# A change to a kernel

A Trainium2 kernel in raw Bass. Each change is traced through the code before it is run; then its result is given, and at the end why.

## The inputs

The reference program's inputs, by name, type and shape:

~~~text
x: float32 [4, 256, 256]
ctx_512: float32 [4, 256, 64]
g_xattn: float32 [1]
g_ffn: float32 [1]
L0_xattn_W0: float32 [8, 64, 32]
L0_xattn_a_self0: float32 [8, 32]
L0_xattn_a_neigh0: float32 [8, 32]
L0_xattn_b0: float32 [8, 32]
L0_xattn_W1: float32 [8, 256, 32]
L0_xattn_a_self1: float32 [8, 32]
L0_xattn_a_neigh1: float32 [8, 32]
L0_xattn_b1: float32 [8, 32]
L0_ffn_router_w: float32 [16, 256]
L0_ffn_router_bias: float32 [16]
L0_ffn_Wu: float32 [16, 256, 128]
L0_ffn_Wg: float32 [16, 256, 128]
L0_ffn_Wd: float32 [16, 128, 256]
L0_ffn_Su: float32 [1, 256, 256]
L0_ffn_Sg: float32 [1, 256, 256]
L0_ffn_Sd: float32 [1, 256, 256]
~~~

## The kernel

This version passes the check below. Parts that the changes do not touch are left out, as marked.

~~~python
from contextlib import ExitStack
import concourse.bass as bass
from concourse import mybir
F32 = mybir.dt.float32
F32R = mybir.dt.float32r
U32 = mybir.dt.uint32
ALU = mybir.AluOpType
ACT = mybir.ActivationFunctionType
AX = mybir.AxisListType
P = 128
HEADS, F_OUT = 8, 32
# ... lines 12 to 22 stand in the diff
LO_ROW = 32
UNITS = ((0, 0), (1, 0), (2, 0), (0, 1), (3, 0), (1, 1), (2, 1), (3, 1))
MASK_SLOT = {-1: 0, 0: 1, 1: 2, 2: 3}
SLOT = {u: k for k, u in enumerate(UNITS)}
GROUPS = 4
def flamingo_block(nc, x, ctx_t, gates, w0, w1, a_self, a_neigh, b0, b1, router_t, router_bias,
                   wu, wg, su, sg, wd, sd, out):
    B, N, D = x.shape
    T = N // P
    C = D // P
    HF = HEADS * F_OUT
    HO = F_OUT + 1
    F_IN = ctx_t.shape[1]
    LAYERS = 2
    NU = len(UNITS)
    x_view = x.rearrange("g (t p) d -> g p t d", p=P)
    out_view = out.rearrange("g (t p) d -> g p t d", p=P)
    with ExitStack() as ctx:
        def sb(name, shape, dt=F32):
            return ctx.enter_context(nc.sbuf_tensor(name, shape, dt))
        def psum(name, shape):
            return ctx.enter_context(nc.psum_tensor(name, shape, F32))
# ... lines 45 to 59 stand in the diff
        a_bc = [[sb(f"a{i}_{n}", [P, HF]) for n in ("self", "neigh")] for i in range(LAYERS)]
        gate_raw = sb("gate_raw", [P, 2])
        gate = sb("gate", [P, 2])
        rt_raw = sb("rt_raw", [P, C, EXPERTS])
# ... lines 64 to 77 left out
        x_max = sb("x_max", [P, B, T])
        x_less = sb("x_less", [P, T, D])
# ... lines 80 to 97 stand in the diff
        z_pos = sb("z_pos", [P, T, HF])
        att = sb("att", [P, T, HF])
        h1_t = sb("h1_t", [P, 2, C, N])
# ... lines 101 to 103 left out
        x_hi = sb("x_hi", [P, B, C, N], F32R)
        x_lo = sb("x_lo", [P, B, C, N], F32R)
# ... lines 106 to 115 left out
        comb_rows = sb("comb_rows", [64, B, N], F32R)
        y_out = x_hat
# ... lines 118 to 129 stand in the diff
        gat_landed = [sem(f"gat{i}_landed") for i in range(LAYERS)]
        router_landed = sem("router_landed")
        up_landed = [sem(f"up_landed{i}") for i in range(STEPS // LOT)]
        down_landed = sem("down_landed")
        out_stored = sem("out_stored")
        pool_const, const_ready = sem("pool_const"), sem("const_ready")
        gate_ready, sel_ready, rt_ready = sem("gate_ready"), sem("sel_ready"), sem("rt_ready")
        gat_ready, masks_ready = sem("gat_ready"), sem("masks_ready")
        up_hi_ready, up_ready = sem("up_hi_ready"), sem("up_ready")
        dve_step, pool_step = sem("dve_step"), sem("pool_step")
# ... lines 140 to 150 stand in the diff
        xhat_ready, xhat_turned = sem("xhat_ready"), sem("xhat_turned")
        hi_ready, lo_ready = sem("hi_ready"), sem("lo_ready")
        logits_ready, rexp_in, rexp_out = sem("logits_ready"), sem("rexp_in"), sem("rexp_out")
        comb_ready, comb_turned, comb_rows_ready = (sem("comb_ready"), sem("comb_turned"),
                                                    sem("comb_rows_ready"))
        dve_ffn = sem("dve_ffn")
        up_done, comb_spread, tanh_done = sem("up_done"), sem("comb_spread"), sem("tanh_done")
        ug_read, hid_ready, down_done, y_ready = (sem("ug_read"), sem("hid_ready"),
                                                  sem("down_done"), sem("y_ready"))
# ... lines 160 to 162 left out
        def graph_after(k, layer):
            a, i = unit(k)
            return a if i == layer else None
        @block.sync
        def _(sp):
            def load_graph(a):
                sp.dma_start(x_res[:, a], x_view[a]).then_inc(x_landed[a], 16)
                sp.dma_start(xc_t[0:F_IN, a, :], ctx_t[a]).then_inc(ctx_landed[a], 16)
            load_graph(0)
            sp.dma_start(w_raw[0][0:F_IN], w0.rearrange("(c p) n -> p c n", p=F_IN)).then_inc(gat_landed[0], 16)
            sp.dma_start(a_bc[0][0][:], a_self[0].partition_broadcast(P)).then_inc(gat_landed[0], 16)
            sp.dma_start(a_bc[0][1][:], a_neigh[0].partition_broadcast(P)).then_inc(gat_landed[0], 16)
            sp.dma_start(w_raw[0][F_IN:F_IN + 1, 0, :], b0.partition_broadcast(1)).then_inc(gat_landed[0], 16)
            load_graph(1)
            sp.dma_start(gate_raw[:], gates.partition_broadcast(P)).then_inc(gates_landed, 16)
            load_graph(2)
# ... lines 179 to 185 stand in the diff
            for n, first in enumerate(range(0, STEPS, LOT)):
                if first >= RAW_SLOTS:
                    sp.wait_ge(up_ready, first - RAW_SLOTS + LOT)
                for k, (routed, shared) in enumerate(((wu, su), (wg, sg))):
# ... lines 190 to 202 left out
            sp.wait_ge(out_stored, 16 * B)
        @block.gpsimd
        def _(pool):
            steps = [0]
            def link(ins):
                ins.then_inc(pool_step, 1)
                steps[0] += 1
                pool.wait_ge(pool_step, steps[0])
            pool.memset(ident[:], 0.0).then_inc(pool_const, 1)
# ... lines 212 to 228 stand in the diff
                if a:
                    pool.wait_ge(mask_ready, a)
                for t in range(T):
                    pool.tensor_scalar(x_less[:, t], x_res[:, a, t], x_max[:, a, t:t + 1], None, ALU.subtract)
# ... lines 233 to 236 left out
            def less_gate(a):
                if a == 0:
                    pool.wait_ge(gate_ready, 1)
                for t in range(T):
# ... lines 241 to 252 stand in the diff
            def split(e):
                pool.wait_ge(up_landed[e // LOT], 32 if (e // LOT + 1) * LOT <= EXPERTS else 64)
                raw = up_raw[:, e % RAW_SLOTS]
                pool.tensor_copy(up_hi[:, e], raw).then_inc(up_hi_ready, 1)
                pool.wait_ge(up_hi_ready, e + 1)
                pool.tensor_tensor(up_lo[:, e], raw, up_hi[:, e].bitcast(F32),
                                   ALU.subtract).then_inc(up_ready, 1)
            splits = iter(range(STEPS))
            for k in range(-1, NU + 1):
                if k in MASK_SLOT:
                    mask_scale(MASK_SLOT[k])
                if k + 1 < NU:
# ... lines 265 to 270 stand in the diff
                                                base=-off, pattern=[[-1, EXPERTS], [0, P]],
                                                channel_multiplier=1))
                    pool.tensor_copy(sel[:], sel_f).then_inc(sel_ready, 1)
                if graph_after(k - 1, 1) is not None:
                    norm_rstd(graph_after(k - 1, 1))
                if k >= 0:
                    for _ in range(3):
                        e = next(splits, None)
                        if e is not None:
                            split(e)
        @block.scalar
        def _(act):
# ... lines 283 to 315 stand in the diff
                    act.wait_ge(elu_sum, k)
                act.activation(z_exp[:], z[:], ACT.Exp)
                act.activation(z_pos[:], z[:], ACT.Relu).then_inc(elu_act, 1)
            def evict_h1(a):
# ... lines 320 to 326 stand in the diff
                if a:
                    act.wait_ge(mask_turned, a)
                for t in range(T):
                    last = act.activation(mask[:, t], x_less[:, t], ACT.Exp, scale=m_scale[:, a, t:t + 1])
# ... lines 331 to 365 stand in the diff
                if n >= 2:
                    act.wait_ge(ug_read, n - 1)
                act.activation(th[:, e % 2], ps_ug[e % UG_BANKS][:, 0, :], ACT.Tanh, scale=0.5
# ... lines 369 to 380 left out
        def _(dve):
            marks = [0, 0]
            def mark(ins):
                ins.then_inc(dve_step, 1)
                marks[0] += 1
            def settle():
                dve.wait_ge(dve_step, marks[0])
            def link(ins):
# ... lines 389 to 408 stand in the diff
                    K = F_IN
                mark(dve.memset(w_rows[i][:], 0.0))
                dve.wait_ge(gat_landed[i], 64)
                prod = w_prod[0:K, 0:c, :]
                for side, (a, factor) in enumerate(((a_bc[i][0], 1.0 - SLOPE), (a_bc[i][1], 1.0))):
# ... lines 414 to 417 left out
                    for cc in range(c):
                        to = w_rows[i][0:K, cc, side, :].rearrange("p (g q) -> p g q", g=GROUPS)[:, :, 0:8]
                        of = w_score[0:K, cc, :].rearrange("p (v g) -> p g v", v=2)
                        last = dve.tensor_scalar(to.rearrange("p g (v r) -> p g v r", v=2),
# ... lines 422 to 428 left out
            def moments(src, of_var, ready):
# ... lines 430 to 435 left out
                dve.tensor_scalar(of_var, meanvar[:, :, 1], EPS, None, ALU.add).then_inc(ready, 1)
            def mask_stats(a):
                dve.wait_ge(x_landed[a], 16)
                dve.tensor_reduce(x_max[:, a], x_res[:, a], AX.X, ALU.max).then_inc(x_max_ready, 1)
                moments(x_res[:, a], m_var[:, a], m_var_ready)
            def row_biases(k):
                dve.wait_ge(rows_ready, k + 1)
                if k == 0:
                    dve.wait_ge(masks_ready, 1)
# ... lines 445 to 473 stand in the diff
                dve.tensor_tensor(z[:].rearrange("p t (h o) -> p t h o", h=HEADS), pv[:, :, :, 0:F_OUT],
                                  inv_sum[:].unsqueeze(3).to_broadcast([P, T, HEADS, F_OUT]), ALU.mult
                                  ).then_inc(z_done, 1)
            def add_elu(k):
                a, i = UNITS[k]
                dve.wait_ge(elu_act, k + 1)
                turned = sum(1 for b, l in UNITS[:k] if l == 0)
                if turned:
                    dve.wait_ge(z_turned, turned)
                dve.scalar_tensor_tensor(att[:], z_exp[:], 1.0, z_pos[:], ALU.min, ALU.add).then_inc(elu_sum, 1)
                if i == 1:
                    dve.wait_ge(elu_sum, k + 1)
                    dve.wait_ge(xg_ready, a + 1)
                    dve.scalar_tensor_tensor(x_res[:, a], att[:], gate[:, 0:1], x_res[:, a],
                                             ALU.mult, ALU.add).then_inc(x2_ready, 1)
            def norm_stats(a):
                dve.wait_ge(x2_ready, a + 1)
                moments(x_res[:, a], n_var[:, a], n_var_ready)
            def hat(a):
# ... lines 493 to 495 left out
                for t in range(T):
                    last = dve.tensor_scalar(x_hat[:, t], x_res[:, a, t], meanvar[:, t, 0:1],
                                             n_rstd[:, a, t:t + 1], ALU.subtract, ALU.mult)
# ... lines 499 to 505 stand in the diff
                dve.wait_ge(router_landed, 32)
                link(dve.tensor_copy(rt_hi[:], rt_raw[:]))
                dve.tensor_tensor(rt_lo[:], rt_raw[:], rt_hi[:].bitcast(F32), ALU.subtract).then_inc(rt_ready, 1)
            def top_two_in(a):
                logits = ps_mix[:, 0:T * EXPERTS].rearrange("p (t e) -> p t e", t=T)
                dve.wait_ge(logits_ready, a + 1)
                mark(dve.tensor_reduce(logit_max[:], logits, AX.X, ALU.max))
                link(dve.tensor_tensor(biased[:], logits, rbias[:].unsqueeze(1).to_broadcast([P, T, EXPERTS]),
                                       ALU.add))
                dve.tensor_tensor(r_exp[:], logits, logit_max[:].unsqueeze(2).to_broadcast([P, T, EXPERTS]),
                                  ALU.subtract).then_inc(rexp_in, 1)
            def top_two(a):
                for t in range(T):
                    mark(dve.max(top8[:, t], biased[:, t]))
                settle()
                for t in range(T):
                    mark(dve.max_index(top_at[:, t], top8[:, t], biased[:, t]))
                settle()
                link(dve.tensor_copy(top_at_f[:], top_at[:]))
            def weigh(a):
# ... lines 526 to 538 left out
                dve.scalar_tensor_tensor(combine[:], picked[:], 0.5,
                                         r_inv[:].unsqueeze(2).to_broadcast([P, T, EXPERTS]),
                                         ALU.mult, ALU.mult).then_inc(comb_ready, 1)
            def combine_rows(a):
                dve.wait_ge(comb_turned, a + 1)
                rows = ps_mix[0:EXPERTS, 0:N]
                link(dve.tensor_copy(comb_rows[0:EXPERTS, a], rows))
                dve.tensor_tensor(comb_rows[LO_ROW:LO_ROW + EXPERTS, a], rows,
                                  comb_rows[0:EXPERTS, a].bitcast(F32), ALU.subtract
                                  ).then_inc(comb_rows_ready, 1)
# ... lines 549 to 576 stand in the diff
                dve.wait_ge(tanh_done, n + 1)
                dve.scalar_tensor_tensor(hid[:, e % 2], th[:, e % 2], 1.0, u, ALU.add, ALU.mult
# ... lines 579 to 583 left out
                if e < EXPERTS:
                    dve.tensor_tensor(hid[:, e % 2], hid[:, e % 2], gt, ALU.mult).then_inc(ug_read, 1)
# ... lines 586 to 592 left out
            def final(g):
                dve.wait_ge(down_done, STEPS * (g + 1))
                if g:
                    dve.wait_ge(out_stored, 16 * g)
# ... lines 597 to 606 stand in the diff
                for h in range(HEADS):
                    edge(k, h)
                    task(k, h)
            for g in range(B):
                for e in range(STEPS):
                    step(g, e)
                    if g == 0 and e < 2 * HEADS:
                        task(NU + e // HEADS, e % HEADS)
# ... lines 615 to 625 stand in the diff
                        last = pe.transpose(ps_mix[:, c * N + t * P:c * N + (t + 1) * P],
                                            src[:, t, c * P:(c + 1) * P], ident[:])
# ... lines 628 to 634 stand in the diff
                pe.wait_ge(gat_ready, i + 1)
                if i == 0:
                    pe.wait_ge(ctx_landed[a], 16)
# ... lines 638 to 644 stand in the diff
                        src = xc_t[:, a, :] if i == 0 else h1_t[:, a % 2, c, :]
                        last = pe.matmul(ps_rows[:, side], w_rows[i][:, c, side, :], src,
                                         start=(c == 0), stop=(c == chunks - 1))
                last.then_inc(rows_ready, 1)
# ... lines 649 to 707 stand in the diff
                    for j, (c, l, r) in enumerate(todo):
                        last = pe.matmul(ps_mix[:, t * EXPERTS:(t + 1) * EXPERTS], l[:, a, c, t * P:(t + 1) * P],
                                         r[:, c, :], start=(j == 0), stop=(j == len(todo) - 1))
# ... lines 711 to 717 stand in the diff
            def task(k, h):
                before, after = k - 1, k + 1
                gone, routed = graph_after(before, 1), graph_after(before - 1, 1)
# ... lines 721 to 738 stand in the diff
                    pe.wait_ge(up_ready, e + 1)
                if e == 0:
                    pe.wait_ge(lo_ready, g + 1)
                if n >= UG_BANKS:
                    pe.wait_ge(ug_read, n - UG_BANKS + 1)
                for k in range(2):
                    parts = [(up_hi, x_hi), (up_hi, x_lo), (up_lo, x_hi)]
                    todo = [(c, w, m) for c in range(C) for w, m in parts]
                    for j, (c, w, m) in enumerate(todo):
                        last = pe.matmul(ps_ug[e % UG_BANKS][:, k, :], w[:, e, k, c * P:(c + 1) * P],
                                         m[:, g, c, :], start=(j == 0), stop=(j == len(todo) - 1))
                last.then_inc(up_done, 1)
            def spread_combine(g, e):
# ... lines 752 to 757 left out
                for k in range(2):
                    last = pe.matmul(ps_comb[:, k, :], sel[:, e + k, :], comb_rows[:, g], start=True, stop=True)
                last.then_inc(comb_spread, 1)
            def down(g, e):
# ... lines 762 to 766 left out
                if e == 0:
                    if g:
# ... lines 769 to 793 stand in the diff
                        spread_combine(g, e)
# ... lines 795 to 842 left out
~~~

## The check

Each version is built for the chip and then run in the instruction-level simulator with its race detector on. The run must end, and the outputs must be finite and agree with the reference within bounds. A version can fail by a data race, a semaphore race, a deadlock, NaN or inf, wrong values, a read of memory that it has not written, or a refusal by the build. The simulator fills memory that was never written with NaN and refuses most reads of bytes that still belong to an earlier tile. The race detector takes semaphore waits and drains, with what follows from them, as order. Queue order serves between TensorE's matmuls and transposes, except in the row-tile case below; on another engine it does not order a compute instruction's write after an earlier compute instruction's read, whatever the distance. It also counts as data races, when nothing orders them, two engines on one PSUM bank and 32-partition quadrant, reads included; two matmuls from different row tiles of one tiling mode into one bank and quadrant; and two Pool instructions in which different Q7 cores both read or both write the same 16 partitions, the cores being counted from each operand's start partition. A wait on an engine's compute instruction covers its earlier compute instructions. Most reads of SBUF or PSUM bytes last written under another tensor's name are refused, padding included.

## Change 1, to the kernel above

~~~diff
--- before.py
+++ after.py
@@ -12,11 +12,12 @@
 SLOPE = 0.2
 MASK_SCALE = 1.0e10
 EPS = 1.0e-5
-HALF_ROOM = 38.0
+ROOM = 36.0
 OFF = 1.0e30
 EXPERTS, SHARED = 16, 2
 STEPS = EXPERTS + SHARED
 UG_BANKS = 3
+PAIRS = HEADS // 2
 LAG = 2
 LOT = 3
 RAW_SLOTS = 3
@@ -45,15 +46,20 @@
         def sem(name):
             return ctx.enter_context(nc.semaphore(name))
         ident = sb("ident", [P, P])
-        ones = sb("ones", [1, P])
-        pick = sb("pick", [P, HEADS])
+        pick = sb("pick", [P, 3, HEADS])
         sel = sb("sel", [64, EXPERTS, P], F32R)
         expert_id = sb("expert_id", [P, EXPERTS])
         minus_half = sb("minus_half", [P, T])
+        sel_row = sb("sel_row", [P, 2, P], F32R)
         r_mask = sb("r_mask", [P, 2])
-        b_mask = sb("b_mask", [P, 4])
+        kind = sb("kind", [P, 3])
+        of_half = sb("of_half", [P, 2])
+        t_scale = sb("t_scale", [P, 1])
+        t_room = sb("t_room", [P, 1])
+        of_s = sb("of_s", [P, 1])
+        of_top = sb("of_top", [P, 1])
         w_raw = [sb("w0_raw", [F_IN + 1, 1, HF]), sb("w1_raw", [P, C, HF])]
-        b1_row = sb("b1_row", [1, HF])
+        b1_bc = sb("b1_bc", [P, HF])
         w_rows = [sb("w0_rows", [F_IN + 1, 1, 2, P]), sb("w1_rows", [P, C, 2, P])]
         w_score = sb("w_score", [P, C, HEADS])
         w_prod = sb("w_prod", [P, C, HF])
@@ -80,18 +86,21 @@
         mask = sb("mask", [P, T, D])
         mask_t = sb("mask_t", [P, B, C, N])
         row_max = sb("row_max", [P, 2])
-        over = sb("over", [P, 1])
-        room = sb("room", [P, 1])
-        d_bias = sb("d_bias", [P, 1])
+        both = sb("both", [P, 1])
+        top = sb("top", [P, 1])
+        top_of = sb("top_of", [P, 1])
+        t_bias = sb("t_bias", [P, 1])
         r_bias = sb("r_bias", [P, 2])
-        b_bias = sb("b_bias", [P, 4])
-        rows_e = sb("rows_e", [P, 3, N])
-        rows_h = sb("rows_h", [P, 3, N], F32R)
-        rows_rb = sb("rows_rb", [P, 3, N], F32R)
-        rows_d = sb("rows_d", [P, N])
-        d_nat = sb("d_nat", [P, 2, C, HEADS])
+        rows_e = sb("rows_e", [P, N])
+        rows_h = sb("rows_h", [P, N], F32R)
+        rows_r = sb("rows_r", [P, 2, N], F32R)
+        rows_t = sb("rows_t", [P, N])
+        rows_q = sb("rows_q", [P, N])
+        t_nat = sb("t_nat", [P, 2, C, 3, HEADS])
+        feat_raw = sb("feat_raw", [P, C, HF])
         feat = sb("feat", [P, 2, C, HEADS, HO])
         prob = sb("prob", [P, 4, C, N])
+        pv_t = sb("pv_t", [P, PAIRS, N])
         inv_sum = sb("inv_sum", [P, T, HEADS])
         z = sb("z", [P, T, HF])
         z_exp = sb("z_exp", [P, T, HF])
@@ -118,12 +127,15 @@
         ffn_room = mask_t[:].rearrange("p a c n -> p (a c) n")
         hid, th, hid_out = ffn_room[:, 0:2], ffn_room[:, 2:4], ffn_room[:, 4:7]
         sel_f = down_w[0:64, 0:EXPERTS // 2].rearrange("p a (e q) -> p (a e) q", q=P)
-        ps_edge = [psum(f"ps_edge{i}", [P, 2, N]) for i in range(3)]
+        ps_edge = [psum(f"ps_edge{i}", [P, 2, N]) for i in range(2)]
         ps_rows = psum("ps_rows", [P, 2, N])
         ps_feat = psum("ps_feat", [P, C, HF])
-        ps_pv = psum("ps_pv", [P, T, 512])
-        ps_mix = psum("ps_mix", [P, 512])
-        ps_ug, ps_comb, ps_acc = ps_edge, ps_rows, ps_feat
+        ps_pv = psum("ps_pv", [P, PAIRS, N])
+        ps_nat = psum("ps_nat", [P, T, 512])
+        ps_mix = ps_nat[:, 0, :]
+        ps_ug = ps_edge + [ps_feat]
+        ps_comb = ps_rows
+        ps_acc = ps_pv[:, 0:T, :]
         x_landed = [sem(f"x{a}_landed") for a in range(B)]
         ctx_landed = [sem(f"ctx{a}_landed") for a in range(B)]
         gates_landed = sem("gates_landed")
@@ -140,11 +152,14 @@
         m_var_ready, x_max_ready, m_scale_ready = sem("m_var_ready"), sem("x_max_ready"), sem("m_scale_ready")
         mask_ready, mask_turned, mask_t_ready = sem("mask_ready"), sem("mask_turned"), sem("mask_t_ready")
         xg_ready = sem("xg_ready")
-        rows_ready, feat_ps, r_bias_ready, bias_ready = (sem("rows_ready"), sem("feat_ps"),
-                                                         sem("r_bias_ready"), sem("bias_ready"))
-        rows_exp, rb_ready, d_rows_ready = sem("rows_exp"), sem("rb_ready"), sem("d_rows_ready")
-        feat_ready, d_ps, d_ready = sem("feat_ready"), sem("d_ps"), sem("d_ready")
-        edge_ready, p_done, pv_done = sem("edge_ready"), sem("p_done"), sem("pv_done")
+        rows_ready, feat_ps, r_bias_ready, t_bias_ready = (sem("rows_ready"), sem("feat_ps"),
+                                                           sem("r_bias_ready"), sem("t_bias_ready"))
+        rows_exp, rows_r_ready, rows_t_ready = sem("rows_exp"), sem("rows_r_ready"), sem("rows_t_ready")
+        rows_q_ready, t_ps, t_nat_ready = sem("rows_q_ready"), sem("t_ps"), sem("t_nat_ready")
+        raw_ready, weight_ready, feat_ready = sem("raw_ready"), sem("weight_ready"), sem("feat_ready")
+        pv_zeroed, edge_ready, p_done, pv_done = (sem("pv_zeroed"), sem("edge_ready"), sem("p_done"),
+                                                  sem("pv_done"))
+        pv_out, pv_turned = sem("pv_out"), sem("pv_turned")
         z_done, elu_act, elu_sum, z_turned, h1_ready = (sem("z_done"), sem("elu_act"), sem("elu_sum"),
                                                         sem("z_turned"), sem("h1_ready"))
         x2_ready, n_var_ready, n_rstd_ready = sem("x2_ready"), sem("n_var_ready"), sem("n_rstd_ready")
@@ -179,7 +194,7 @@
             sp.dma_start(w_raw[1][:], w1.rearrange("(c p) n -> p c n", p=P)).then_inc(gat_landed[1], 16)
             sp.dma_start(a_bc[1][0][:], a_self[1].partition_broadcast(P)).then_inc(gat_landed[1], 16)
             sp.dma_start(a_bc[1][1][:], a_neigh[1].partition_broadcast(P)).then_inc(gat_landed[1], 16)
-            sp.dma_start(b1_row[:], b1.partition_broadcast(1)).then_inc(gat_landed[1], 16)
+            sp.dma_start(b1_bc[:], b1.partition_broadcast(P)).then_inc(gat_landed[1], 16)
             load_graph(3)
             sp.dma_start(rt_raw[:], router_t.rearrange("(c p) e -> p c e", p=P)).then_inc(router_landed, 16)
             sp.dma_start(rbias[:], router_bias.partition_broadcast(P)).then_inc(router_landed, 16)
@@ -212,17 +227,16 @@
             pool.memset(pick[:], 0.0).then_inc(pool_const, 1)
             pool.memset(sel_f, 0.0).then_inc(pool_const, 1)
             pool.memset(minus_half[:], -0.5).then_inc(const_ready, 1)
-            pool.memset(ones[:], 1.0).then_inc(const_ready, 1)
-            pool.memset(feat[:, :, :, :, F_OUT:HO], 1.0).then_inc(const_ready, 1)
             pool.memset(comb_rows[:].bitcast(F32), 0.0).then_inc(const_ready, 1)
             pool.wait_ge(pool_const, 3)
             pool.affine_select(out=ident[:], in_=ident[:], compare_op=ALU.not_equal, fill=1.0, base=0,
                                pattern=[[-1, P]], channel_multiplier=1).then_inc(const_ready, 1)
             pool.affine_select(out=pick[:], in_=pick[:], compare_op=ALU.not_equal, fill=1.0, base=0,
-                               pattern=[[-4, 2], [-32, GROUPS]], channel_multiplier=1).then_inc(const_ready, 1)
+                               pattern=[[-1, 3], [-4, 2], [-32, GROUPS]], channel_multiplier=1
+                               ).then_inc(const_ready, 1)
             pool.iota(expert_id[:], pattern=[[1, EXPERTS]], base=0, channel_multiplier=0,
                       allow_small_or_imprecise_dtypes=True).then_inc(const_ready, 1)
-            pool.wait_ge(const_ready, 8)
+            pool.wait_ge(const_ready, 6)
             def mask_scale(a):
                 pool.wait_ge(x_landed[a], 16)
                 pool.wait_ge(x_max_ready, a + 1)
@@ -241,12 +255,26 @@
                     last = pool.tensor_scalar(x_res[:, a, t], x_res[:, a, t], gate[:, 0:1], None, ALU.subtract)
                 last.then_inc(xg_ready, 1)
             def rows_split(k):
-                for r in range(3):
-                    pool.wait_ge(rows_exp, 3 * k + r + 1)
-                    if k and r == 0:
-                        pool.wait_ge(edge_ready, HEADS * k)
-                    pool.tensor_tensor(rows_rb[:, r], rows_e[:, r], rows_h[:, r].bitcast(F32), ALU.subtract
-                                       ).then_inc(rb_ready, 1)
+                pool.wait_ge(rows_exp, k + 1)
+                if k >= 2:
+                    pool.wait_ge(edge_ready, PAIRS * (k - 1))
+                pool.tensor_tensor(rows_r[:, k % 2], rows_e[:], rows_h[:].bitcast(F32), ALU.subtract
+                                   ).then_inc(rows_r_ready, 1)
+            def scale_features(k):
+                i = UNITS[k][1]
+                pool.wait_ge(raw_ready, k + 1)
+                raw = feat_raw[:].rearrange("p c (h o) -> p c h o", h=HEADS)
+                if i == 1:
+                    pool.wait_ge(gat_landed[1], 64)
+                    link(pool.tensor_tensor(feat_raw[:], feat_raw[:],
+                                            b1_bc[:].unsqueeze(1).to_broadcast([P, C, HF]), ALU.add))
+                pool.wait_ge(weight_ready, k + 1)
+                if k >= 2:
+                    pool.wait_ge(pv_done, PAIRS * (k - 1))
+                weight = feat[:, k % 2, :, :, F_OUT:HO]
+                pool.tensor_tensor(feat[:, k % 2, :, :, 0:F_OUT], raw,
+                                   weight.to_broadcast([P, C, HEADS, F_OUT]), ALU.mult
+                                   ).then_inc(feat_ready, 1)
             def norm_rstd(a):
                 pool.wait_ge(n_var_ready, a + 1)
                 pool.tensor_tensor(n_rstd[:, a], n_var[:, a], minus_half[:], ALU.pow).then_inc(n_rstd_ready, 1)
@@ -265,6 +293,8 @@
                     rows_split(k + 1)
                 if k in MASK_SLOT:
                     less_gate(MASK_SLOT[k])
+                if k + 1 < NU:
+                    scale_features(k + 1)
                 if k == -1:
                     for half, off in enumerate((0, LO_ROW)):
                         link(pool.affine_select(out=sel_f, in_=sel_f, compare_op=ALU.not_equal, fill=1.0,
@@ -283,33 +313,36 @@
             def row_exps(k):
                 act.wait_ge(r_bias_ready, k + 1)
                 if k:
-                    act.wait_ge(rb_ready, 3 * k)
-                act.activation(rows_e[:, 0], ps_rows[:, 0], ACT.Exp, bias=r_bias[:, 0:1])
-                act.activation(rows_h[:, 0], ps_rows[:, 0], ACT.Exp, bias=r_bias[:, 1:2]).then_inc(rows_exp, 1)
-                act.wait_ge(bias_ready, k + 1)
-                for v in range(2):
-                    act.activation(rows_e[:, 1 + v], ps_rows[:, 1], ACT.Exp, bias=b_bias[:, v:v + 1])
-                    act.activation(rows_h[:, 1 + v], ps_rows[:, 1], ACT.Exp, bias=b_bias[:, 2 + v:3 + v]
-                                   ).then_inc(rows_exp, 1)
+                    act.wait_ge(rows_r_ready, k)
+                act.activation(rows_e[:], ps_rows[:, 0], ACT.Exp, bias=r_bias[:, 0:1])
+                act.activation(rows_h[:], ps_rows[:, 0], ACT.Exp, bias=r_bias[:, 1:2]).then_inc(rows_exp, 1)
+                act.wait_ge(t_bias_ready, k + 1)
+                act.activation(rows_t[:], ps_rows[:, 1], ACT.Relu, bias=t_bias[:, 0:1], scale=t_scale[:, 0:1]
+                               ).then_inc(rows_t_ready, 1)
+                act.wait_ge(rows_t_ready, k + 1)
                 if k:
-                    act.wait_ge(d_ps, k)
-                act.activation(rows_d[:], ps_rows[:, 1], ACT.Exp, bias=d_bias[:, 0:1], scale=SLOPE
-                               ).then_inc(d_rows_ready, 1)
+                    act.wait_ge(t_ps, k)
+                act.activation(rows_q[:], rows_t[:], ACT.Exp, bias=t_room[:, 0:1], scale=-1.0
+                               ).then_inc(rows_q_ready, 1)
             def evict_features(k):
                 act.wait_ge(feat_ps, k + 1)
-                if k == 0:
-                    act.wait_ge(const_ready, 8)
-                if k >= 2:
-                    act.wait_ge(pv_done, HEADS * (k - 1))
-                act.activation(feat[:, k % 2, :, :, 0:F_OUT],
-                               ps_feat[:].rearrange("p c (h o) -> p c h o", h=HEADS), ACT.Copy
-                               ).then_inc(feat_ready, 1)
-            def evict_d(k):
-                act.wait_ge(d_ps, k + 1)
+                if k:
+                    act.wait_ge(feat_ready, k)
+                act.activation(feat_raw[:], ps_feat[:], ACT.Copy).then_inc(raw_ready, 1)
+            def evict_t(k):
+                act.wait_ge(t_ps, k + 1)
                 if k >= 2:
                     act.wait_ge(p_done, HEADS * (k - 1))
-                act.activation(d_nat[:, k % 2].rearrange("p c h -> p (c h)"), ps_mix[:, 0:C * HEADS], ACT.Copy
-                               ).then_inc(d_ready, 1)
+                    act.wait_ge(weight_ready, k - 1)
+                act.activation(t_nat[:, k % 2].rearrange("p c j h -> p (c j h)"),
+                               ps_nat[:, 1, 0:C * 3 * HEADS], ACT.Copy).then_inc(t_nat_ready, 1)
+            def evict_pv(k):
+                act.wait_ge(pv_done, PAIRS * (k + 1))
+                if k:
+                    act.wait_ge(pv_turned, k)
+                for half in range(2):
+                    last = act.activation(pv_t[:, 2 * half:2 * half + 2], ps_pv[:, 2 * half:2 * half + 2], ACT.Copy)
+                last.then_inc(pv_out, 1)
             def elu(k):
                 act.wait_ge(z_done, k + 1)
                 if k:
@@ -320,7 +353,7 @@
                 act.wait_ge(z_turned, a + 1)
                 if a >= 2:
                     act.wait_ge(feat_ps, SLOT[(a - 2, 1)] + 1)
-                act.activation(h1_t[:, a % 2].rearrange("p c n -> p (c n)"), ps_mix[:], ACT.Copy, bias=-1.0
+                act.activation(h1_t[:, a % 2].rearrange("p c n -> p (c n)"), ps_mix, ACT.Copy, bias=-1.0
                                ).then_inc(h1_ready, 1)
             def mask_exp(a):
                 act.wait_ge(m_scale_ready, a + 1)
@@ -331,35 +364,38 @@
                 last.then_inc(mask_ready, 1)
             def evict_mask(a):
                 act.wait_ge(mask_turned, a + 1)
-                act.activation(mask_t[:, a].rearrange("p c n -> p (c n)"), ps_mix[:], ACT.Copy
+                act.activation(mask_t[:, a].rearrange("p c n -> p (c n)"), ps_mix, ACT.Copy
                                ).then_inc(mask_t_ready, 1)
             def high(a):
                 act.wait_ge(xhat_turned, a + 1)
-                act.activation(x_hi[:, a].rearrange("p c n -> p (c n)"), ps_mix[:], ACT.Copy
+                act.activation(x_hi[:, a].rearrange("p c n -> p (c n)"), ps_mix, ACT.Copy
                                ).then_inc(hi_ready, 1)
             def route_exp(a):
                 act.wait_ge(rexp_in, a + 1)
                 act.activation(r_exp[:], r_exp[:], ACT.Exp).then_inc(rexp_out, 1)
             def task(k, h):
                 before, after = k - 1, k + 1
+                gone, routed = graph_after(before, 1), graph_after(before - 1, 1)
+                if h == 0 and 0 <= before < NU:
+                    evict_pv(before)
                 if h == 0 and 0 <= after < NU:
                     evict_features(after)
-                if h == 1 and 0 <= before < NU:
-                    elu(before)
                 if h == 2 and 0 <= after < NU:
                     row_exps(after)
-                if h == 3 and graph_after(before, 0) is not None:
+                if h == 2 and routed is not None:
+                    route_exp(routed)
+                if h == 3 and 0 <= before < NU:
+                    elu(before)
+                if h == 4 and 0 <= after < NU:
+                    evict_t(after)
+                if h == 5 and graph_after(before, 0) is not None:
                     evict_h1(graph_after(before, 0))
-                if h == 4 and 0 <= after < NU:
-                    evict_d(after)
-                if h == 5 and graph_after(before, 1) is not None:
-                    high(graph_after(before, 1))
                 if h == 5 and k in MASK_SLOT:
                     mask_exp(MASK_SLOT[k])
                 if h == 6 and k in MASK_SLOT:
                     evict_mask(MASK_SLOT[k])
-                if h == 1 and graph_after(before - 1, 1) is not None:
-                    route_exp(graph_after(before - 1, 1))
+                if h == 7 and gone is not None:
+                    high(gone)
             def gate_tanh(g, e):
                 n = STEPS * g + e
                 act.wait_ge(up_done, n + 1)
@@ -389,20 +425,27 @@
                 mark(ins)
                 settle()
             def row_masks():
-                dve.wait_ge(const_ready, 8)
+                dve.wait_ge(const_ready, 6)
                 cols = ident[:].rearrange("p (g q) -> p g q", g=GROUPS)
-                low_r = cols[:, :, 0:8].rearrange("p g (s b) -> p g s b", b=2)[:, :, :, 1]
-                mark(dve.tensor_reduce(r_mask[:, 1:2], low_r, AX.XY, ALU.add))
+                rows = cols[:, :, 0:8].rearrange("p g (v j) -> p g v j", j=4)
+                for j in range(3):
+                    mark(dve.tensor_reduce(kind[:, j:j + 1], rows[:, :, :, j], AX.XY, ALU.add))
                 for v in range(2):
-                    mark(dve.tensor_reduce(b_mask[:, v:v + 1], cols[:, :, 4 * v:4 * v + 4], AX.XY, ALU.add))
-                    mark(dve.tensor_reduce(b_mask[:, 2 + v:3 + v], cols[:, :, 4 * v + 2:4 * v + 4], AX.XY, ALU.add))
+                    mark(dve.tensor_reduce(of_half[:, v:v + 1], cols[:, :, 4 * v:4 * v + 2], AX.XY, ALU.add))
                 settle()
-                for m, less in ((r_mask[:, 1:2], HALF_ROOM), (b_mask[:], -HALF_ROOM)):
-                    mark(dve.tensor_scalar(m, m, 1.0, OFF, ALU.subtract, ALU.mult))
+                for v in range(2):
+                    mark(dve.tensor_copy(sel_row[:, v, :], of_half[:, v:v + 1].to_broadcast([P, P])))
+                mark(dve.memset(r_mask[:, 0:1], ROOM))
+                mark(dve.tensor_scalar(r_mask[:, 1:2], kind[:, 1:2], 1.0, OFF, ALU.subtract, ALU.mult))
+                mark(dve.tensor_scalar(t_scale[:], kind[:, 0:1], 1.0 - SLOPE, None, ALU.mult))
+                mark(dve.tensor_tensor(of_s[:], kind[:, 0:1], kind[:, 1:2], ALU.subtract))
+                mark(dve.tensor_tensor(of_top[:], kind[:, 1:2], kind[:, 2:3], ALU.add))
+                mark(dve.memset(t_room[:], ROOM))
                 settle()
-                mark(dve.memset(r_mask[:, 0:1], HALF_ROOM))
-                mark(dve.tensor_scalar(r_mask[:, 1:2], r_mask[:, 1:2], HALF_ROOM, None, ALU.add))
-                dve.tensor_scalar(b_mask[:], b_mask[:], HALF_ROOM, None, ALU.subtract).then_inc(masks_ready, 1)
+                mark(dve.tensor_scalar(r_mask[:, 1:2], r_mask[:, 1:2], ROOM, None, ALU.add))
+                link(dve.tensor_tensor(t_scale[:], t_scale[:], kind[:, 1:2], ALU.subtract))
+                dve.scalar_tensor_tensor(t_scale[:], kind[:, 2:3], -SLOPE, t_scale[:], ALU.mult, ALU.add
+                                         ).then_inc(masks_ready, 1)
             def gat_weights(i):
                 K, c = w_raw[i].shape[0], w_raw[i].shape[1]
                 if i == 0:
@@ -445,29 +488,36 @@
                 link(dve.tensor_reduce(row_max[:], ps_rows[:], AX.X, ALU.max))
                 s, t = row_max[:, 0:1], row_max[:, 1:2]
                 if k:
-                    dve.wait_ge(d_rows_ready, k)
+                    dve.wait_ge(rows_q_ready, k)
                 dve.tensor_scalar(r_bias[:], r_mask[:], s, None, ALU.subtract).then_inc(r_bias_ready, 1)
-                mark(dve.scalar_tensor_tensor(over[:], t, -(1.0 - SLOPE), s, ALU.mult, ALU.subtract))
-                link(dve.tensor_scalar(room[:], t, -SLOPE, 2 * HALF_ROOM, ALU.mult, ALU.add))
-                link(dve.scalar_tensor_tensor(d_bias[:], over[:], 0.0, room[:], ALU.min, ALU.add))
-                dve.tensor_scalar(b_bias[:], b_mask[:], s, d_bias[:, 0:1], ALU.add, ALU.add).then_inc(bias_ready, 1)
+                link(dve.tensor_tensor(both[:], s, t, ALU.add))
+                link(dve.scalar_tensor_tensor(top[:], t, SLOPE, both[:], ALU.mult, ALU.max))
+                link(dve.tensor_tensor(top_of[:], of_top[:], top[:], ALU.mult))
+                dve.scalar_tensor_tensor(t_bias[:], of_s[:], s, top_of[:], ALU.mult, ALU.add
+                                         ).then_inc(t_bias_ready, 1)
+            def feature_weights(k):
+                dve.wait_ge(t_nat_ready, k + 1)
+                if k >= 2:
+                    dve.wait_ge(pv_done, PAIRS * (k - 1))
+                dve.tensor_tensor(feat[:, k % 2, :, :, F_OUT], t_nat[:, k % 2, :, 1, :], t_nat[:, k % 2, :, 2, :],
+                                  ALU.max).then_inc(weight_ready, 1)
             def edge(k, h):
                 a, i = UNITS[k]
                 n = HEADS * k + h
-                dve.wait_ge(edge_ready, n + 1)
+                dve.wait_ge(edge_ready, n // 2 + 1)
                 if h == 0:
-                    dve.wait_ge(d_ready, k + 1)
+                    dve.wait_ge(t_nat_ready, k + 1)
                     dve.wait_ge(mask_t_ready, a + 1)
                 if n >= 4:
-                    dve.wait_ge(pv_done, n - 3)
+                    dve.wait_ge(pv_done, n // 2 - 1)
                 for c in range(C):
-                    last = dve.scalar_tensor_tensor(prob[:, n % 4, c, :], ps_edge[n % 3][:, c, :],
-                                                    d_nat[:, k % 2, c, h:h + 1], mask_t[:, a, c, :],
+                    last = dve.scalar_tensor_tensor(prob[:, n % 4, c, :], ps_edge[n // 2 % 2][:, h % 2, :],
+                                                    t_nat[:, k % 2, c, 0, h:h + 1], mask_t[:, a, c, :],
                                                     ALU.max, ALU.mult)
                 last.then_inc(p_done, 1)
             def normalise(k):
-                dve.wait_ge(pv_done, HEADS * (k + 1))
-                pv = ps_pv[:, :, 0:HEADS * HO].rearrange("p t (h o) -> p t h o", h=HEADS)
+                dve.wait_ge(pv_turned, k + 1)
+                pv = ps_nat[:].rearrange("p t (h o) -> p t h o", h=HEADS)
                 link(dve.reciprocal(inv_sum[:].unsqueeze(3), pv[:, :, :, F_OUT:HO]))
                 if k:
                     dve.wait_ge(elu_act, k)
@@ -499,7 +549,7 @@
                 last.then_inc(xhat_ready, 1)
             def low(a):
                 dve.wait_ge(hi_ready, a + 1)
-                dve.tensor_tensor(x_lo[:, a].rearrange("p c n -> p (c n)"), ps_mix[:],
+                dve.tensor_tensor(x_lo[:, a].rearrange("p c n -> p (c n)"), ps_mix,
                                   x_hi[:, a].rearrange("p c n -> p (c n)").bitcast(F32),
                                   ALU.subtract).then_inc(lo_ready, 1)
             def router_weights():
@@ -549,28 +599,30 @@
             def task(k, h):
                 before, after = k - 1, k + 1
                 gone, routed = graph_after(before, 1), graph_after(before - 1, 1)
-                if h == 0 and 0 <= before < NU:
-                    normalise(before)
+                if h == 0 and routed is not None:
+                    low(routed)
                 if h == 1 and 0 <= after < NU:
                     row_biases(after)
                 if h == 1 and routed is not None:
-                    top_two(routed)
+                    top_two_in(routed)
                 if h == 2 and 0 <= before < NU:
-                    add_elu(before)
-                if h == 3 and gone is not None:
-                    norm_stats(gone)
+                    normalise(before)
                 if h == 3 and k in MASK_SLOT:
                     mask_stats(MASK_SLOT[k])
                 if h == 3 and routed is not None:
+                    top_two(routed)
+                if h == 4 and 0 <= before < NU:
+                    add_elu(before)
+                if h == 4 and routed is not None:
                     weigh(routed)
-                if h == 4 and gone is not None:
+                if h == 5 and 0 <= after < NU:
+                    feature_weights(after)
+                if h == 5 and gone is not None:
+                    norm_stats(gone)
+                if h == 6 and routed is not None:
+                    combine_rows(routed)
+                if h == 6 and gone is not None:
                     hat(gone)
-                if h == 5 and routed is not None:
-                    combine_rows(routed)
-                if h == 5 and gone is not None:
-                    low(gone)
-                if h == 7 and gone is not None:
-                    top_two_in(gone)
             def step(g, e):
                 n = STEPS * g + e
                 u, gt = ps_ug[e % UG_BANKS][:, 0, :], ps_ug[e % UG_BANKS][:, 1, :]
@@ -597,10 +649,12 @@
                 dve.scalar_tensor_tensor(y_out[:], ps_acc[:], gate[:, 1:2], x_res[:, g], ALU.mult, ALU.add
                                          ).then_inc(y_ready, 1)
             dve.memset(xc_t[F_IN:F_IN + 1], 1.0).then_inc(const_ready, 1)
+            dve.memset(ps_pv[:], 0.0).then_inc(pv_zeroed, 1)
             mask_stats(0)
             row_masks()
             gat_weights(0)
             row_biases(0)
+            feature_weights(0)
             gat_weights(1)
             router_weights()
             for k in range(NU):
@@ -615,11 +669,11 @@
                 final(g)
         @block.tensor
         def _(pe):
-            mix_free = [None]
-            def take_mix(sem_of_reader, value):
-                if mix_free[0] is not None:
-                    pe.wait_ge(*mix_free[0])
-                mix_free[0] = (sem_of_reader, value)
+            nat_free = [None, None]
+            def take(bank, sem_of_reader, value):
+                if nat_free[bank] is not None:
+                    pe.wait_ge(*nat_free[bank])
+                nat_free[bank] = (sem_of_reader, value)
             def four_turns(src, done):
                 for t in range(T):
                     for c in range(C):
@@ -628,7 +682,7 @@
                 last.then_inc(done, 1)
             def turn_mask(a):
                 pe.wait_ge(mask_ready, a + 1)
-                take_mix(mask_t_ready, a + 1)
+                take(0, mask_t_ready, a + 1)
                 four_turns(mask, mask_turned)
             def rows(k):
                 a, i = UNITS[k]
@@ -638,7 +692,7 @@
                 else:
                     pe.wait_ge(h1_ready, a + 1)
                 if k:
-                    pe.wait_ge(d_rows_ready, k)
+                    pe.wait_ge(rows_q_ready, k)
                 chunks = w_raw[i].shape[1]
                 for side in range(2):
                     for c in range(chunks):
@@ -649,59 +703,71 @@
             def features(k):
                 a, i = UNITS[k]
                 if k:
-                    pe.wait_ge(feat_ready, k)
+                    pe.wait_ge(raw_ready, k)
                 for t in range(T):
                     if i == 0:
                         last = pe.matmul(ps_feat[:, t], xc_t[:, a, t * P:(t + 1) * P], w_raw[0][:, 0, :],
                                          start=True, stop=True)
                     else:
                         for c in range(C):
-                            pe.matmul(ps_feat[:, t], h1_t[:, a % 2, c, t * P:(t + 1) * P], w_raw[1][:, c, :],
-                                      start=(c == 0), stop=False)
-                        last = pe.matmul(ps_feat[:, t], ones[:], b1_row[:], start=False, stop=True)
+                            last = pe.matmul(ps_feat[:, t], h1_t[:, a % 2, c, t * P:(t + 1) * P], w_raw[1][:, c, :],
+                                             start=(c == 0), stop=(c == C - 1))
                 last.then_inc(feat_ps, 1)
-            def spread_d(k):
-                pe.wait_ge(d_rows_ready, k + 1)
-                take_mix(d_ready, k + 1)
+            def spread_t(k):
+                pe.wait_ge(rows_q_ready, k + 1)
+                take(1, t_nat_ready, k + 1)
+                W = 3 * HEADS
                 for c in range(C):
-                    last = pe.matmul(ps_mix[:, c * HEADS:(c + 1) * HEADS], rows_d[:, c * P:(c + 1) * P], pick[:],
+                    last = pe.matmul(ps_nat[:, 1, c * W:(c + 1) * W], rows_q[:, c * P:(c + 1) * P],
+                                     pick[:].rearrange("p j h -> p (j h)"), start=True, stop=True)
+                last.then_inc(t_ps, 1)
+            def edges(k, j):
+                n = PAIRS * k + j
+                if j == 0:
+                    pe.wait_ge(rows_r_ready, k + 1)
+                if n >= 2:
+                    pe.wait_ge(p_done, 2 * (n - 1))
+                for h in range(2 * j, 2 * j + 2):
+                    g, v = h % GROUPS, h // GROUPS
+                    q = slice(32 * g, 32 * g + 8)
+                    last = pe.matmul(ps_edge[n % 2][:, h % 2, :], sel_row[q, v, :], rows_r[q, k % 2, :],
                                      start=True, stop=True)
-                last.then_inc(d_ps, 1)
-            def edges(k, h):
-                n = HEADS * k + h
-                g, v = h % GROUPS, h // GROUPS
-                pe.wait_ge(rb_ready, 3 * k + 2 + v)
-                if n >= 3:
-                    pe.wait_ge(p_done, n - 2)
-                q = slice(32 * g, 32 * g + 8)
-                for c in range(C):
-                    last = pe.matmul(ps_edge[n % 3][:, c, :], rows_rb[q, 1 + v, c * P:(c + 1) * P],
-                                     rows_rb[q, 0, :], start=True, stop=True)
                 last.then_inc(edge_ready, 1)
-            def weighted(k, h):
-                n = HEADS * k + h
-                pe.wait_ge(p_done, n + 1)
-                if h == 0:
+            def weighted(k, j):
+                n = PAIRS * k + j
+                pe.wait_ge(p_done, 2 * (n + 1))
+                if j == 0:
                     pe.wait_ge(feat_ready, k + 1)
                     if k:
-                        pe.wait_ge(z_done, k)
-                for t in range(T):
-                    for c in range(C):
-                        last = pe.matmul(ps_pv[:, t, h * HO:(h + 1) * HO], prob[:, n % 4, c, t * P:(t + 1) * P],
-                                         feat[:, k % 2, c, h, :], start=(c == 0), stop=(c == C - 1))
+                        pe.wait_ge(pv_out, k)
+                    else:
+                        pe.wait_ge(pv_zeroed, 1)
+                for c in range(C):
+                    for h in range(2 * j, 2 * j + 2):
+                        at = 64 * (h % 2)
+                        last = pe.matmul(ps_pv[at:at + HO, j, :], feat[:, k % 2, c, h, :],
+                                         prob[:, (HEADS * k + h) % 4, c, :], start=(c == 0), stop=(c == C - 1))
                 last.then_inc(pv_done, 1)
+            def turn_pv(k):
+                pe.wait_ge(pv_out, k + 1)
+                take(0, z_done, k + 1)
+                take(1, z_done, k + 1)
+                for t in range(T):
+                    for j in range(PAIRS):
+                        last = pe.transpose(ps_nat[:, t, j * P:(j + 1) * P], pv_t[:, j, t * P:(t + 1) * P], ident[:])
+                last.then_inc(pv_turned, 1)
             def turn_z(k, a):
                 pe.wait_ge(elu_sum, k + 1)
-                take_mix(h1_ready, a + 1)
+                take(0, h1_ready, a + 1)
                 four_turns(att, z_turned)
             def turn_hat(a):
                 pe.wait_ge(xhat_ready, a + 1)
-                take_mix(lo_ready, a + 1)
+                take(0, lo_ready, a + 1)
                 four_turns(x_hat, xhat_turned)
             def route(a):
                 if a == 0:
                     pe.wait_ge(rt_ready, 1)
-                take_mix(rexp_in, a + 1)
+                take(0, rexp_in, a + 1)
                 for t in range(T):
                     parts = [(x_hi, rt_hi), (x_lo, rt_hi), (x_hi, rt_lo)]
                     todo = [(c, l, r) for c in range(C) for l, r in parts]
@@ -711,7 +777,7 @@
                 last.then_inc(logits_ready, 1)
             def turn_combine(a):
                 pe.wait_ge(comb_ready, a + 1)
-                take_mix(comb_rows_ready, a + 1)
+                take(0, comb_rows_ready, a + 1)
                 for t in range(T):
                     last = pe.transpose(ps_mix[0:EXPERTS, t * P:(t + 1) * P], combine[:, t, :], ident[:])
                 last.then_inc(comb_turned, 1)
@@ -721,18 +787,20 @@
                 if h == 0 and 0 <= after < NU:
                     rows(after)
                     features(after)
-                if h == 3 and graph_after(before, 0) is not None:
+                if h == 0 and routed is not None:
+                    route(routed)
+                if h == 1 and 0 <= before < NU:
+                    turn_pv(before)
+                if h == 4 and 0 <= after < NU:
+                    spread_t(after)
+                if h == 5 and graph_after(before, 0) is not None:
                     turn_z(before, graph_after(before, 0))
-                if h == 4 and 0 <= after < NU:
-                    spread_d(after)
-                if h == 4 and routed is not None:
+                if h == 5 and routed is not None:
                     turn_combine(routed)
-                if h == 5 and gone is not None:
-                    turn_hat(gone)
                 if h == 6 and k in MASK_SLOT:
                     turn_mask(MASK_SLOT[k])
                 if h == 7 and gone is not None:
-                    route(gone)
+                    turn_hat(gone)
             def up(g, e):
                 n = STEPS * g + e
                 if g == 0:
@@ -769,25 +837,24 @@
                         pe.wait_ge(y_ready, g)
                     else:
                         pe.wait_ge(down_landed, 32)
+                        pe.wait_ge(pv_out, NU)
                 for t in range(T):
                     last = pe.matmul(ps_acc[:, t, :], hid_out[:, e % 3, t * P:(t + 1) * P], down_w[:, e, :],
                                      start=(e == 0 and t == 0), stop=(e == STEPS - 1), skip_group_check=True)
                 last.then_inc(down_done, 1)
-            pe.wait_ge(const_ready, 8)
+            pe.wait_ge(const_ready, 6)
             for h in range(HEADS):
                 task(-1, h)
             edges(0, 0)
-            edges(0, 1)
             for k in range(NU):
-                for h in range(HEADS):
-                    weighted(k, h)
-                    if h % 2 == 0:
-                        for ahead in (h + 2, h + 3):
-                            if ahead < HEADS:
-                                edges(k, ahead)
-                            elif k + 1 < NU:
-                                edges(k + 1, ahead - HEADS)
-                    task(k, h)
+                for j in range(PAIRS):
+                    if j + 1 < PAIRS:
+                        edges(k, j + 1)
+                    elif k + 1 < NU:
+                        edges(k + 1, 0)
+                    task(k, 2 * j)
+                    weighted(k, j)
+                    task(k, 2 * j + 1)
             for g in range(B):
                 for e in range(STEPS):
                     if e % 2 == 0 and e < EXPERTS:
~~~

### Trace

1. Hunks in order.
- Constants: `ROOM = 36`, `PAIRS = 4`.
- SBUF: `ones` is removed, `pick` becomes [P,3,8], and `sel_row`, `kind`, `t_*`, `b1_bc`, `rows_*`, `t_nat`, `feat_raw` and `pv_t` are new.
- PSUM: two `ps_edge`; `ps_pv` [P,4,N]; `ps_nat` [P,T,512]; `ps_mix` is `ps_nat[:,0]`; `ps_ug` gains `ps_feat`; `ps_acc` is `ps_pv[:,0:T]`.
- Semaphores: `pv_zeroed`, `pv_out`, `pv_turned`, `raw_ready` and `weight_ready` are among the new ones.
- SP: `b1` is broadcast to 128 partitions.
- Pool: `const_ready` 8→6, new `rows_split` and `scale_features`.
- ACT: `row_exps`, `evict_features`, `evict_t`, `evict_pv`, new task order.
- DVE: `row_masks`, `row_biases`, `feature_weights`, `edge`, `normalise`, new task order, memset of `ps_pv`.
- PE: `take` per bank, `spread_t`, paired `edges` and `weighted`, `turn_pv`, new main loop.

2. Shapes and PSUM space. `four_turns` fills `ps_mix` (512 columns) with C·N, and HF = 256 equals D, so C = 2, N = 256 and T = 2. Banks: `ps_edge` 2×1, `ps_rows` 1, `ps_feat` 1, `ps_pv` 4·256·4 B = 4096 B = 2, `ps_nat` 2. The total is 8, the number of banks per partition. The SBUF total cannot be formed, since lines 64 to 77 and 101 to 115 are largely left out.

3. `const_ready`. Pool increments it for `minus_half`, `comb_rows`, `ident`, `pick` and `expert_id`, giving 5. The DVE `xc_t` memset gives 1. The total of 6 matches every wait.

4. `edges(k, j)` on TensorE. The loop is `for h in range(2 * j, 2 * j + 2)`, with `g = h % GROUPS` and `q = slice(32 * g, 32 * g + 8)`. The output is `ps_edge[n % 2][:, h % 2, :]`.
- First trip, `edges(0, 0)`, n = 0. For h = 0, g = 0 and the operands `sel_row[0:8, 0, :]` and `rows_r[0:8, 0, :]` write `ps_edge[0][:, 0, :]`. For h = 1, g = 1 and the operands at partitions 32:40 write `ps_edge[0][:, 1, :]`.
- j = 1: g = 2 and 3, partitions 64:72 and 96:104, both into `ps_edge[1]`.
- Last trip, k = 7, j = 3, n = 31: h = 6 and 7 give g = 2 and 3, both into `ps_edge[1]`.

`ps_edge[i]` is [P, 2, 256] fp32, which is 2048 B and exactly one bank. Each stationary operand `sel_row[q, v, :]` has 128 columns, so each output covers all four quadrants. Both matmuls have K = 8 and 128 columns, so they share one tiling mode.

Do two row tiles write one bank and quadrant without order? The Trainium skill, "TensorE: Matmul & The Clock Gate", states that the row of a tile position follows the operands' start partition, and that small-K matmuls in distinct row groups run concurrently. The Trainium skill, "PSUM — Partial Sum Buffer", states that different row tiles cannot access one bank at the same time and that software must synchronise them. It reports an error for two such writes into one bank and quadrant.

Between the two matmuls there is no `wait_ge` and no drain. The only waits, `rows_r_ready` and `p_done`, stand before the loop, and only `last` increments `edge_ready`. The old `edges` used one `q` for both matmuls into `ps_edge[n % 3]`, so one bank saw one row tile per call. The check excludes row tiles from TensorE queue order. Row tiles 0 and 32 therefore conflict in `ps_edge[0]` on the first call, on every schedule.

5. Does anything stop the run before `edges(0, 0)`? PE `task(-1, ·)` runs `rows(0)` and `features(0)`, then `spread_t(0)` at h = 4 and `turn_mask(0)` at h = 6.
- ACT task −1 runs `evict_features(0)`, `row_exps(0)`, `evict_t(0)`, `mask_exp(0)` and `evict_mask(0)`; the ACT driver loop is in lines 369 to 380, left out.
- DVE runs `mask_stats(0)`, `row_masks`, `gat_weights(0)`, `row_biases(0)` and `feature_weights(0)`, which waits `t_nat_ready ≥ 1`.
- That value comes from `evict_t(0)`, behind `t_ps ≥ 1`, behind `rows_q_ready ≥ 1`, behind `t_bias_ready ≥ 1` from `row_biases(0)`, which is earlier on DVE.
- Pool k = −1 runs `mask_scale(0)` and `rows_split(0)`, which waits `rows_exp ≥ 1`.

Each wait has an earlier producer, so the chain reaches `edges(0, 0)`.

6. Races in the prologue.
- In `ps_rows`, DVE's `tensor_reduce` is linked before `r_bias_ready` rises, and ACT reads after that wait.
- `spread_t` writes bank 1 of `ps_nat` (48 columns), which ACT reads after `t_ps`. `turn_mask` uses bank 0.
- `rows_t` is read by ACT after `act.wait_ge(rows_t_ready, k + 1)`.
- `t_room` and `t_scale` precede `masks_ready`, which `row_biases(0)` waits on before `t_bias_ready`.
- `sel_row` is written by DVE before `masks_ready`. PE reaches it through `r_bias_ready`, `rows_exp` and `rows_r_ready`.
- In `row_masks`, `settle()` separates the writes of `kind` and `of_half` from their reads, and the two `t_scale` updates are linked.

All of these close on a printed wait.

7. Operands and written bytes.
- `sel_row` is F32R and is written by a DVE `tensor_copy`, the same form as `rt_hi`. The Trainium skill does not say whether a broadcast source changes legality.
- `pick` selects partition j + 4v + 32g, which is at most 2 + 4 + 96 = 102 and in range.
- `dve.memset(ps_pv[:], 0.0)` is an fp32 write to PSUM, which VectorE may make.
- It covers partitions 33:64 and 97:128, which `weighted` never writes and `evict_pv` reads, and PE waits `pv_zeroed ≥ 1`.
- `feat[..., F_OUT]`, formerly memset, is now written by `feature_weights` before Pool's `weight_ready` wait.

8. `weighted`. Outputs start at partitions 0 and 64 with M = 33, so they cover quadrants 0–1 and 2–3 with K = 128. These are column tiles in disjoint quadrants, and each `start=True` clears only its own quadrants. Pair j+1 in the same bank starts after pair j's group has stopped. `prob` slot n % 4 is guarded by `pv_done ≥ n // 2 − 1`: n = 4 needs 1, meaning pair 0 has read slots 0 and 1. The `ps_edge` reuse at n = 2 waits `p_done ≥ 2`, both heads of pair 0.

9. `ps_nat` sharing. `turn_pv(k)` takes both banks with `z_done`. `normalise` reads h·64 + o, which matches `j * P` plus 64·(h % 2). The later `spread_t` waits `z_done` through `take(1, …)`. In PE task k, `route` (h = 0) needs `lo_ready` from DVE h = 0, and `turn_pv` (h = 1) needs `rexp_in` from DVE h = 1. DVE `edge(k, 1)` needs only `edge_ready` for pair 0, issued earlier, so no cycle forms there. The reuse of `ps_feat` and `ps_edge` in the FFN phase depends on lines left out, and any fault there comes later.

10. Weighing. The certain fault is in step 4: two back-to-back matmuls from row tiles 0 and 32 write `ps_edge[0]`, one bank and all quadrants, with nothing between them, at the first `edges(0, 0)`. A build refusal over space or the F32R copy would come earlier, but no printed line shows one. Numerical error would show only at the end. The forecast is a data race on the PSUM bank.

Verdict before the run: it fails with a data race (chance of passing: 5 in 100).

### Result

The version failed with a data race.

~~~text
PsumBankConflict: PSUM bank conflict (core 0): PE WRITE(ps_edge0) and the earlier PE WRITE(ps_edge0) both use PSUM bank 0, partitions 0-31, and nothing orders them: the earlier instruction is PE instruction #11 and engine PE is only synchronized with PE instructions through #6. PSUM collision: two Tensor Engine matmuls from different row tiles (stationary operands at SBUF partitions 0 and 32, tiling mode 32x128) write the same PSUM bank quadrant (partitions 0-127 and 0-127) without ordering. The PE array runs different row tiles of one tiling mode concurrently; on trn2 this is NRT error 1004 (PSUM_COLLISION) at 4 or more fp32 columns per matmul and silently wrong sums at 1-2 columns.
Prior Instruction I-2075 :  PE Matmult wait:S[rows_r_ready]>=1 out=[dt.float32@ps_edge0_set:[[512, 128], [1, 256]]] in=[dt.float32r@rows_r_set:[[512, 8], [1, 256]], dt.float32r@sel_row_set:[[256, 8], [1, 128]]] start_tensor_calc=True stop_tensor_calc=True tile_size=(32, 128) tile_position=(0, 0) 
Current Instruction I-2076 :  PE Matmult out=[dt.float32@ps_edge0_set+256:[[512, 128], [1, 256]]] in=[dt.float32r@rows_r_set+16384:[[512, 8], [1, 256]], dt.float32r@sel_row_set+8192:[[256, 8], [1, 128]]] start_tensor_calc=True stop_tensor_calc=True tile_size=(32, 128) tile_position=(32, 0)  update:S[edge_ready]++1
~~~

## Trying a fix

Step 4 of the trace found this fault: instructions I-2075 and I-2076 are heads 0 and 1 of `edges(0, 0)`, at row tiles (0, 0) and (32, 0), both in `ps_edge0`. Numbering heads as `2 * g + v` gives each pair one row tile.

~~~diff
--- before.py
+++ after.py
@@ -233,5 +233,5 @@
                                pattern=[[-1, P]], channel_multiplier=1).then_inc(const_ready, 1)
             pool.affine_select(out=pick[:], in_=pick[:], compare_op=ALU.not_equal, fill=1.0, base=0,
-                               pattern=[[-1, 3], [-4, 2], [-32, GROUPS]], channel_multiplier=1
+                               pattern=[[-1, 3], [-32, GROUPS], [-4, 2]], channel_multiplier=1
                                ).then_inc(const_ready, 1)
             pool.iota(expert_id[:], pattern=[[1, EXPERTS]], base=0, channel_multiplier=0,
@@ -461,5 +461,5 @@
                     for cc in range(c):
                         to = w_rows[i][0:K, cc, side, :].rearrange("p (g q) -> p g q", g=GROUPS)[:, :, 0:8]
-                        of = w_score[0:K, cc, :].rearrange("p (v g) -> p g v", v=2)
+                        of = w_score[0:K, cc, :].rearrange("p (g v) -> p g v", v=2)
                         last = dve.tensor_scalar(to.rearrange("p g (v r) -> p g v r", v=2),
                                                  of.unsqueeze(3).to_broadcast([K, GROUPS, 2, 4]),
@@ -729,5 +729,5 @@
                     pe.wait_ge(p_done, 2 * (n - 1))
                 for h in range(2 * j, 2 * j + 2):
-                    g, v = h % GROUPS, h // GROUPS
+                    g, v = h // 2, h % 2
                     q = slice(32 * g, 32 * g + 8)
                     last = pe.matmul(ps_edge[n % 2][:, h % 2, :], sel_row[q, v, :], rows_r[q, k % 2, :],
~~~

Both heads of pair j now read partitions from 32 * j, so one row tile writes each bank per call; reuse two pairs later waits on `p_done`. The score rows, `pick` and `edges` must agree on the head order, and all three are patched. Semaphore counts and space do not move. The remaining risk is a left-out line that assumes the old order, or a numerical or ordering fault behind the first one. Chance of passing: 80 in 100.

The patched version passed the check.

The run confirms that one row tile per `edges` call removes the race, with no second fault shown; it was not run on a chip. The three hunks are one renumbering of heads, and no run tested one alone. The patch cures the fault and keeps the paired heads. It adds no wait. A semaphore wait between the two matmuls would also serve.

## Why change 1 failed

The deciding rule comes from the Trainium skill, "PSUM — Partial Sum Buffer": different row tiles may not access one bank at once, and software must order them. Before the change, both matmuls of a call shared one `q`, and the next head wrote another bank, `ps_edge[n % 3]`. A chip would meet this fault too: the skill reports error 1004 from 4 fp32 columns per matmul, and these write 256.

The trace in hindsight. The forecast was right, and step 4 decided it. Step 1 lists all of `rows_*` as new, but `rows_e` and `rows_h` only shrink from [P, 3, N] to [P, N]. Step 9 is false in one clause: for k ≥ 1, `edge(k, 1)` waits not only on `edge_ready` but also on `pv_done ≥ n // 2 − 1 = 4k − 1`. That count is reached by `weighted(k - 1, 2)`, which PE issues earlier, so the conclusion that no cycle forms there stands. The results settle the doubts of steps 2 and 7: the build accepted the space and the broadcast copy into F32R `sel_row`. Step 5 rested on the left-out ACT driver loop, and step 9 left the FFN reuse of `ps_feat` and `ps_edge` to left-out lines; the patched version changes none of these and passed. The trace named no second fault, and no run showed one.

To carry over. When a change packs two small-K matmuls into one PSUM bank, compute each operand's start partition and each output's bank and quadrants. Different row tiles of one tiling mode writing one bank and quadrant need a wait or an explicit drain between them, separate banks or quadrants, or operands brought onto one row tile.
